# A change to a kernel

A Trainium2 kernel in raw Bass. Each change is traced through the code before it is run; then its result is given, and at the end why.

## The inputs

From the reference program:

~~~python
kernel_name = 'mk_prb_d1_jaxref_r4_e43d69'
_drawn_inputs = setup_inputs
def setup_inputs(seed: int=0):
    np.random.seed(seed)
    _w = jnp.asarray
    def _L0_attn_setup():
        import jax, jax.numpy as jnp
        import numpy as np
        import math
        D_MODEL = 256
        NUM_HEADS = 16
        D_HEAD = D_MODEL // NUM_HEADS
        N_FREQ = D_HEAD // 2 + 1
        COMPRESSION_RATIO = 0.5
        def _spectral_filter(t, mask):
            tf = jnp.fft.rfft(t, axis=-1)
            tf = tf * mask
            return jnp.fft.irfft(tf, n=t.shape[-1], axis=-1).astype(t.dtype)
        key = jax.random.key(seed)
        k_x, k_qkv, k_out, k_b, k_m = jax.random.split(key, 5)
        B, S = (2, 512)
        x = jax.random.normal(k_x, (B, S, D_MODEL), dtype=jnp.float32)
        w_qkv = jax.random.normal(k_qkv, (D_MODEL, 3 * D_MODEL), dtype=jnp.float32) / math.sqrt(D_MODEL)
        w_out = jax.random.normal(k_out, (D_MODEL, D_MODEL), dtype=jnp.float32) / math.sqrt(D_MODEL)
        b_out = jax.random.normal(k_b, (D_MODEL,), dtype=jnp.float32) * 0.01
        init_logit = math.log(COMPRESSION_RATIO / (1.0 - COMPRESSION_RATIO))
        mask_logits = init_logit + 0.1 * jax.random.normal(k_m, (N_FREQ,), dtype=jnp.float32)
        return {'x': x, 'w_qkv': w_qkv, 'w_out': w_out, 'b_out': b_out, 'mask_logits': mask_logits}
    _L0_attn_in = _L0_attn_setup()
    def _L0_ffn_setup():
        import jax, jax.numpy as jnp
        import numpy as np
        import math
        BETA = 0.9
        THRESHOLD = 1.0
        NUM_STEPS = 5
        ALPHA = 2.0
        @jax.custom_vjp
        def spike_fn(u):
            return (u > 0).astype(u.dtype)
        def _spike_fwd(u):
            return (spike_fn(u), u)
        def _spike_bwd(u, g):
            s = jnp.pi / 2.0 * ALPHA * u
            return (g * (ALPHA / 2.0) / (1.0 + s * s),)
        spike_fn.defvjp(_spike_fwd, _spike_bwd)
        key = jax.random.key(seed)
        k1, k2, k3 = jax.random.split(key, 3)
        n_embd = 256
        x = jax.random.normal(k1, (4, 512, n_embd), dtype=jnp.float32)
        W_fc = jax.random.normal(k2, (4 * n_embd, n_embd), dtype=jnp.float32) / math.sqrt(n_embd)
        W_proj = jax.random.normal(k3, (n_embd, 4 * n_embd), dtype=jnp.float32) / math.sqrt(4 * n_embd)
        return {'x': x, 'W_fc': W_fc, 'W_proj': W_proj}
    _L0_ffn_in = _L0_ffn_setup()
    _d = {'L0_attn_x': _L0_attn_in['x'], 'L0_attn_w_qkv': _L0_attn_in['w_qkv'], 'L0_attn_w_out': _L0_attn_in['w_out'], 'L0_attn_b_out': _L0_attn_in['b_out'], 'L0_attn_mask_logits': _L0_attn_in['mask_logits'], 'L0_ffn_W_fc': _L0_ffn_in['W_fc'], 'L0_ffn_W_proj': _L0_ffn_in['W_proj']}
    _x0 = _d['L0_attn_x']
    _d['L0_attn_x'] = jax.random.normal(jax.random.fold_in(jax.random.key(seed), 1), (2, 2048, 256), dtype=_x0.dtype)
    del _x0
    return _d
def setup_inputs(seed=0):
    import zlib
    import numpy as np
    out = dict(_drawn_inputs(seed))
    spreads = {}
    factors = {'L0_attn_b_out': 7.009, 'L0_attn_mask_logits': 35.705}
    for name, (base, spread) in spreads.items():
        noise = np.random.default_rng([zlib.crc32(name.encode()), seed]).standard_normal(out[name].shape)
        drawn = base * np.exp(spread * noise) if base else spread * noise
        out[name] = jnp.asarray(drawn.astype(out[name].dtype))
    for name, factor in factors.items():
        out[name] = (out[name] * factor).astype(out[name].dtype)
    return out
~~~

## The kernel

This version passes the check below.

~~~python
from contextlib import ExitStack
import numpy as np
import concourse.bass as bass
from concourse import mybir
P = 128
B, S, D = 2, 2048, 256
H, DH = 16, 16
F = 4 * D
NF = DH // 2 + 1
TOK = B * S
KC = D // P
NT = TOK // P
TB = S // P
BLK = 512
NB = TOK // BLK
KT = BLK // P
QB = 2 * H * DH // P
FC = F // P
HALF = S // 2
ROWS = 4 * DH + 2
UNITS = 2 * TB
STEPS = 2 * TB
LEAD = 8
FIRST_MAX = 2 * (UNITS - LEAD)
LAG = 2
FIRST = 6
PS = 4
QK_BANKS = 2
AHEAD = [0, 4, 8, 8]
USES = 5
STACK = 6 * 16
SIDE = 4 * DH
SPIKES = 5
BETA = 0.9
EPS = 1e-5
SCALE = float(DH) ** -0.5
F32 = mybir.dt.float32
F32R = mybir.dt.float32r
BF16 = mybir.dt.bfloat16
ALU = mybir.AluOpType
ACT = mybir.ActivationFunctionType
AX = mybir.AxisListType.X
def build(nc, x, wqk, wv, wout, bout, logits, wfc, wproj, basis, eye, out):
    with ExitStack() as ctx:
        def sb(name, shape, dt=F32):
            return ctx.enter_context(nc.sbuf_tensor(name, shape, dt))
        def sem(name):
            return ctx.enter_context(nc.semaphore(name))
        qk_dram = nc.dram_tensor("qk_scratch", [2, H, 2, DH, TOK], F32, kind="Internal").ap()
        zero_dram = nc.dram_tensor("zero_scratch", [2, S], F32, kind="Internal").ap()
        xnT = sb("xnT", [P, KC, TOK])
        v_all = sb("v_all", [P, NT, D])
        attn = sb("attn", [P, NT, D])
        counts = sb("counts", [P, NT, D], BF16)
        qst = [sb(f"qst{i}", [ROWS, S], F32R) for i in range(2)]
        kst = [sb(f"kst{i}", [ROWS, S], F32R) for i in range(2)]
        qup = sb("qup", [P, S], F32R)
        kup = [sb(f"kup{i}", [P, HALF], F32R) for i in range(2)]
        probs = sb("probs", [P, PS, HALF])
        vst = [sb(f"vst{i}", [P, TB, 32]) for i in range(2)]
        wfc_sb = sb("wfc_sb", [P, KC, F])
        wproj_sb = sb("wproj_sb", [P, FC, D])
        wout_sb = sb("wout_sb", [P, KC, D])
        bout_sb = sb("bout_sb", [P, D])
        ident = sb("ident", [P, P])
        relu_sb = sb("relu_sb", [P, FC, P])
        hid_sb = sb("hid_sb", [P, FC, P])
        y_sb = sb("y_sb", [P, D])
        lif = sb("lif", [P, 7, D])
        o_sb = sb("o_sb", [P, 2, TB // 2, 32])
        pmax = sb("pmax", [P, TB, 4])
        nmax = sb("nmax", [P, 8])
        shift = sb("shift", [P, 16])
        shiftT = sb("shiftT", [16, P])
        rden = sb("rden", [P, TB // 2])
        stats = sb("stats", [P, KT, 6])
        meanvar = sb("meanvar", [P, KT, 2])
        rstd = sb("rstd", [P, 5, KT])
        carrier = sb("carrier", [P, 2])
        filt = sb("filt", [P, 3, NF])
        x_in = attn[:, 0:2 * KT, :].rearrange("p (b k) d -> p b k d", b=2)
        x_norm = attn[:, 2 * KT:4 * KT, :].rearrange("p (b k) d -> p b k d", b=2)
        xb = probs[:, 0:2, :].rearrange("p b (c t) -> p b c t", c=KC)
        hilo = [t.rearrange("p (c t) -> p c t", c=2) for t in
                (probs[:, 2, :], probs[:, 3, :], relu_sb[:, :, :].rearrange("p f t -> p (f t)"),
                 hid_sb[:, :, :].rearrange("p f t -> p (f t)"))]
        early = counts[:, :, :].bitcast(F32).rearrange("p a b -> p (a b)")
        basis_sb = early[:, 0:NF * P].rearrange("p (f e) -> p f e", f=NF)
        at = NF * P
        wqk_raw = early[:, at:at + QB * D].rearrange("p (b d) -> p b d", b=QB)
        at += QB * D
        wqk_sb = early[:, at:at + KC * QB * P].rearrange("p (c e) -> p c e", c=KC)
        at += KC * QB * P
        wv_sb = early[:, at:at + KC * D].rearrange("p (c e) -> p c e", c=KC)
        at += KC * D
        filter_sb = early[:, at:at + P]
        assert at + 2 * P <= NT * D // 2
        filter_acc = [filter_sb, early[:, at + P:at + 2 * P]]
        x_end = [t[:, :, :].rearrange("p f t -> p (f t)").rearrange("p (k d) -> p k d", k=KT)
                 for t in (relu_sb, hid_sb)]
        attn_end = v_all[:, 0:2 * KT, :].rearrange("p (b k) d -> p b k d", b=2)
        attnT_end = v_all[:, 2 * KT:4 * KT, :].rearrange("p (b k) d -> p b (k d)", b=2)
        out_end = v_all[:, 4 * KT:6 * KT, :].rearrange("p (b k) d -> p b k d", b=2)
        ring = ctx.enter_context(nc.psum_tensor("ring", [P, 3, HALF], F32))
        banks = ctx.enter_context(nc.psum_tensor("banks", [P, 2, BLK], F32))
        po, misc = banks[:, 0, :], banks[:, 1, :]
        even_slot, max_slot, odd_slot = (ring[:, k, :] for k in range(3))
        end_slot = [even_slot, odd_slot]
        def score_slot(g):
            return ring[:, (4 * (g // 2) + 2 * (g % 2)) % 3, :]
        def unit_slot(g):
            return ring[:, (4 * (g // 2) + 2 * (g % 2) + 1) % 3, :]
        mx = max_slot.rearrange("p (c e) -> p c e", c=2)
        proj_end = [max_slot.rearrange("p (k d) -> p k d", k=KT),
                    banks[:, :, :].rearrange("p b (c d) -> p (b c) d", c=2)]
        ident_in = sem("ident_in")
        logits_in = sem("logits_in")
        const_in = sem("const_in")
        late_in = sem("late_in")
        preset = sem("preset")
        zero_out = sem("zero_out")
        filt_act = sem("filt_act")
        filt_dve = sem("filt_dve")
        fold_done = sem("fold_done")
        fold_taken = sem("fold_taken")
        x_landed = [sem(f"x_landed{i}") for i in range(2)]
        ln_step = sem("ln_step")
        var_ready = sem("var_ready")
        std_ready = sem("std_ready")
        ln_done = sem("ln_done")
        tr_done = sem("tr_done")
        xb_ready = sem("xb_ready")
        xnt_copied = sem("xnt_copied")
        qk_ready = sem("qk_ready")
        hi_ready = sem("hi_ready")
        lo_done = sem("lo_done")
        stored = [sem(f"stored{i}") for i in range(QB)]
        v_ready = sem("v_ready")
        v_taken = sem("v_taken")
        stack_in = [sem(f"stack_in{i}") for i in range(2)]
        blank_in = sem("blank_in")
        qup_in = [sem(f"qup_in{i}") for i in range(2)]
        kup_in = [sem(f"kup_in{i}") for i in range(2)]
        mx_ready = sem("mx_ready")
        mx_taken = sem("mx_taken")
        max_step = sem("max_step")
        shift_split = sem("shift_split")
        shift_in = sem("shift_in")
        score_ready = sem("score_ready")
        exp_done = sem("exp_done")
        pv_done = sem("pv_done")
        vst_ready = sem("vst_ready")
        po_taken = sem("po_taken")
        misc_full = sem("misc_full")
        misc_taken = sem("misc_taken")
        den_ready = sem("den_ready")
        normalised = sem("normalised")
        squared = sem("squared")
        lif_step = sem("lif_step")
        lif_done = sem("lif_done")
        end_x = [sem(f"end_x{i}") for i in range(2)]
        end_staged = sem("end_staged")
        end_spikes = sem("end_spikes")
        end_tr = sem("end_tr")
        end_trT = sem("end_trT")
        end_proj = sem("end_proj")
        end_base = sem("end_base")
        end_sum = sem("end_sum")
        end_out = [sem(f"end_out{i}") for i in range(2)]
        x_blocks = x.rearrange("b (n k p) d -> (b n) p k d", k=KT, p=P)
        out_blocks = out.rearrange("b (n k p) d -> (b n) p k d", k=KT, p=P)
        def use(i, k):
            return USES * i + 1 + k
        UP_A, SHIFT_1, UP_B, DOWN, SHIFT_0 = range(USES)
        def qk_psum(w):
            return banks[:, w % QK_BANKS, :]
        block = ctx.enter_context(nc.Block())
        @block.sync
        def _(sp):
            def load_x(t, p):
                sp.dma_start(x_in[:, p], x_blocks[t]).then_inc(x_landed[p], 16)
            load_x(0, 0)
            sp.dma_start(filt[:, 0, :], logits.partition_broadcast(P)).then_inc(logits_in, 16)
            sp.dma_start(ident[:], eye).then_inc(ident_in, 16)
            sp.dma_start(basis_sb, basis).then_inc(const_in, 16)
            sp.dma_start(wqk_raw, wqk).then_inc(const_in, 16)
            sp.dma_start(wv_sb, wv.rearrange("(c p) e -> p c e", p=P)).then_inc(const_in, 16)
            load_x(1, 1)
            sp.wait_ge(preset, 1)
            for r in range(2):
                for c in range(2):
                    sp.dma_start(zero_dram[r:r + 1, c * HALF:(c + 1) * HALF],
                                 probs[0:1, 3, :]).then_inc(zero_out, 16)
            def store_block(t):
                for w in range(QB):
                    g = w % 2
                    sp.wait_ge(lo_done, QB * t + w + 1 + QK_BANKS)
                    for part in range(2):
                        dst = qk_dram[w // 2, g * 8:(g + 1) * 8, part, :, bass.ds(t * BLK, BLK)]
                        sp.dma_start(dst, hilo[w][:, part, :]).then_inc(stored[w], 16)
            def load_stack(h, b):
                tok = slice(b * S, (b + 1) * S)
                for part in range(2):
                    for dup in range(2):
                        r = (2 * part + dup) * DH
                        sp.dma_start(qst[b][r:r + DH, :].bitcast(F32), qk_dram[0, h, part, :, tok]).then_inc(stack_in[b], 16)
                for dup in range(2):
                    r = dup * 2 * DH
                    src = qk_dram[1, h, :, :, tok].rearrange("r d t -> (r d) t")
                    sp.dma_start(kst[b][r:r + 2 * DH, :].bitcast(F32), src).then_inc(stack_in[b], 16)
            def load_upper_keys(h, b):
                for dup in range(2):
                    r = SIDE + dup * 2 * DH
                    src = qk_dram[1, h, :, :, b * S:(b + 1) * S].rearrange("r d (u c e) -> (r d) u c e", u=2, c=2)
                    sp.dma_start(kup[b][r:r + 2 * DH, :].rearrange("p (u e) -> p u e", u=2).bitcast(F32),
                                 src[:, :, 1, :]).then_inc(kup_in[b], 16)
            def load_upper_queries(h, b, half):
                cols = slice(half * HALF, (half + 1) * HALF)
                for part in range(2):
                    for dup in range(2):
                        r = SIDE + (2 * part + dup) * DH
                        src = qk_dram[0, h, part, :, b * S + half * HALF:b * S + (half + 1) * HALF]
                        sp.dma_start(qup[r:r + DH, cols].bitcast(F32), src).then_inc(qup_in[half], 16)
            def store_shift(n, b, half):
                sp.wait_ge(misc_taken, n[1] + 1)
                for r in range(2):
                    dst = qst[b][4 * DH + r:4 * DH + r + 1, half * HALF:(half + 1) * HALF]
                    sp.dma_start(dst.bitcast(F32), shiftT[8 * r:8 * r + 8, :]).then_inc(shift_in, 16)
            def next_x(t, p):
                sp.wait_ge(ln_done, t + 1)
                load_x(t + 2, p)
            with sp.Fori(0, NB // 4) as n:
                for p in range(2):
                    next_x(2 * n + p, p)
                    store_block(2 * n + p)
            for t in range(NB // 2, NB):
                if t < NB - 2:
                    next_x(t, t % 2)
                if t == NB // 2:
                    for w in range(QB):
                        sp.wait_ge(stored[w], 32 * (NB // 2 + 1))
                    sp.wait_ge(zero_out, 64)
                    load_stack(0, 0)
                    sp.dma_start(qst[0][4 * DH:ROWS, :].bitcast(F32), zero_dram).then_inc(blank_in, 16)
                    load_upper_keys(0, 0)
                    load_upper_queries(0, 0, 1)
                store_block(t)
                if t == NB // 2:
                    sp.dma_start(wfc_sb[:], wfc.rearrange("(c p) e -> p c e", p=P)).then_inc(late_in, 16)
                if t == NB // 2 + 1:
                    sp.dma_start(wproj_sb[:], wproj.rearrange("(c p) e -> p c e", p=P)).then_inc(late_in, 16)
                if t == NB // 2 + 2:
                    sp.dma_start(wout_sb[:], wout.rearrange("(c p) e -> p c e", p=P)).then_inc(late_in, 16)
                    sp.dma_start(bout_sb[:], bout.partition_broadcast(P)).then_inc(late_in, 16)
            store_shift((0, 0), 0, 0)
            for w in range(QB):
                sp.wait_ge(stored[w], 32 * (NB + 1))
            def head(h, b, last=False):
                i = 2 * h + b
                if not last:
                    sp.wait_ge(exp_done, STEPS * i + 2)
                    load_stack(h + b, 1 - b)
                    load_upper_keys(h + b, 1 - b)
                    load_upper_queries(h + b, 1 - b, 0)
                store_shift((None, use(i, SHIFT_1)), b, 1)
                if not last:
                    sp.wait_ge(mx_ready, FIRST_MAX + STEPS * i + LEAD)
                    load_upper_queries(h + b, 1 - b, 1)
                    store_shift((None, use(i, SHIFT_0)), 1 - b, 0)
            for h in range(H - 1):
                for b in range(B):
                    head(h, b)
            head(H - 1, 0)
            head(H - 1, 1, last=True)
            def end_load(t, p):
                sp.dma_start(x_end[p], x_blocks[t]).then_inc(end_x[p], 16)
            sp.wait_ge(misc_full, use(NT - 1, DOWN) + 1)
            end_load(0, 0)
            end_load(1, 1)
            def end_store(t, p):
                sp.wait_ge(end_sum, t + 3)
                sp.dma_start(out_blocks[t], out_end[:, p]).then_inc(end_out[p], 16)
            with sp.Fori(0, NB // 2 - 1) as n:
                for p in range(2):
                    t = 2 * n + p
                    sp.wait_ge(end_spikes, t + 1)
                    end_load(t + 2, p)
                    end_store(t, p)
            for t in range(NB - 2, NB):
                end_store(t, t % 2)
            for p in range(2):
                sp.wait_ge(end_out[p], 16 * (NB // 2 + 1))
        @block.gpsimd
        def _(pool):
            pool.memset(probs[0:1, 3, :], 0.0).then_inc(preset, 1)
            pool.wait_ge(preset, 1)
            pool.memset(lif[:, 4, :], 0.0).then_inc(preset, 1)
            for i in range(2):
                pool.wait_ge(preset, 2 + 3 * i)
                pool.memset(kst[i][4 * DH:ROWS, :].bitcast(F32), 1.0).then_inc(preset, 1)
                pool.wait_ge(preset, 3 + 3 * i)
                pool.memset(vst[i][:, :, DH:DH + 1], 1.0).then_inc(preset, 1)
                pool.wait_ge(preset, 4 + 3 * i)
                pool.memset(vst[i][:, :, DH + 1:32], 0.0).then_inc(preset, 1)
            pool.sem_inc(tr_done, 2)
            pool.sem_inc(xnt_copied, 2)
            pool.sem_inc(lo_done, QK_BANKS)
            pool.sem_inc(mx_taken, 2)
            pool.sem_inc(exp_done, 2)
            pool.sem_inc(pv_done, PS)
            for w in range(QB):
                pool.sem_inc(stored[w], 32)
            for s in range(2):
                pool.sem_inc(end_out[s], 16)
            pool.sem_inc(squared, 2)
            for free in (v_taken, lif_done):
                pool.sem_inc(free, 1)
            for free in (end_tr, end_trT, end_proj, end_sum):
                pool.sem_inc(free, 2)
            with pool.Fori(0, NB // 2) as n:
                for p in range(2):
                    t = 2 * n + p
                    pool.wait_ge(xb_ready, t + 1)
                    pool.tensor_copy(xnT[:, :, bass.ds(t * BLK, BLK)], xb[:, p]).then_inc(xnt_copied, 1)
            def stage_v(h, b, after):
                pool.wait_ge(pv_done, after)
                pool.tensor_copy(vst[b][:, :, 0:DH],
                                 v_all[:, b * TB:(b + 1) * TB, bass.ds(h * DH, DH)]).then_inc(vst_ready, 1)
            pool.wait_ge(v_taken, NB + 1)
            stage_v(0, 0, PS)
            mem, decayed, upd, acc, zeros, *spks = (lif[:, k, :] for k in range(7))
            LIF_LINKS = 4 * (SPIKES - 1) + 2
            def head(h, b, last=False):
                i = 2 * h + b
                if not last:
                    stage_v(h + b, 1 - b, STEPS * i + PS)
                for part, k in enumerate((UP_A, UP_B)):
                    c = slice(part * FC // 2, (part + 1) * FC // 2)
                    pool.wait_ge(misc_taken, use(i, k) + 1)
                    pool.tensor_tensor(hid_sb[:, c], relu_sb[:, c], relu_sb[:, c], ALU.mult).then_inc(squared, 1)
                n = LIF_LINKS * i
                pool.wait_ge(misc_taken, use(i, DOWN) + 1)
                pool.tensor_tensor(acc, zeros, zeros, ALU.add)
                pool.tensor_scalar(spks[0], y_sb[:], 1.0, None, ALU.is_gt)
                pool.tensor_scalar(decayed, y_sb[:], BETA, None, ALU.mult).then_inc(lif_step, 1)
                for step in range(1, SPIKES):
                    pool.wait_ge(lif_step, n + 1)
                    pool.tensor_tensor(upd, decayed, y_sb[:], ALU.add).then_inc(lif_step, 1)
                    pool.wait_ge(lif_step, n + 2)
                    pool.tensor_tensor(mem, upd, spks[(step + 1) % 2], ALU.subtract).then_inc(lif_step, 1)
                    pool.wait_ge(lif_step, n + 3)
                    pool.tensor_tensor(acc, acc, spks[(step + 1) % 2], ALU.add).then_inc(lif_step, 1)
                    pool.tensor_scalar(spks[step % 2], mem, 1.0, None, ALU.is_gt)
                    pool.tensor_scalar(decayed, mem, BETA, None, ALU.mult).then_inc(lif_step, 1)
                    n += 4
                pool.wait_ge(lif_step, n + 1)
                pool.tensor_tensor(acc, acc, spks[(SPIKES - 1) % 2], ALU.add).then_inc(lif_step, 1)
                pool.wait_ge(lif_step, n + 2)
                pool.tensor_tensor(carrier[:, 1:2], zeros[:, 0:1], zeros[:, 0:1], ALU.add)
                pool.tensor_copy(counts[:, bass.ds(i, 1), :].rearrange("p a d -> p (a d)"), acc).then_inc(lif_done, 1)
            for h in range(H - 1):
                for b in range(B):
                    head(h, b)
            head(H - 1, 0)
            head(H - 1, 1, last=True)
        @block.scalar
        def _(act):
            act.wait_ge(logits_in, 16)
            act.activation(filt[:, 1, :], filt[:, 0, :], ACT.Exp, scale=-1.0).then_inc(filt_act, 1)
            def deviation(t):
                act.wait_ge(var_ready, t + 1)
                act.activation(rstd[:, 1, :], rstd[:, 0, :], ACT.Sqrt).then_inc(std_ready, 1)
            def take_transposed(t, p):
                act.wait_ge(tr_done, t + 1 + 2)
                act.wait_ge(xnt_copied, t + 1)
                act.activation(xb[:, p], even_slot.rearrange("p (c e) -> p c e", c=KC),
                               ACT.Copy).then_inc(xb_ready, 1)
            def take_high(t):
                for w in range(QB):
                    act.wait_ge(qk_ready, QB * t + w + 1)
                    act.wait_ge(stored[w], 32 * (t + 1))
                    act.activation(hilo[w][:, 0, :].bitcast(F32R), qk_psum(w), ACT.Copy).then_inc(hi_ready, 1)
            def take_v(t):
                act.wait_ge(v_ready, t + 1)
                act.activation(v_all[:, bass.ds(t * KT, KT), :], odd_slot.rearrange("p (k d) -> p k d", k=KT),
                               ACT.Copy).then_inc(v_taken, 1)
            def take_shift(u, landed):
                act.wait_ge(misc_full, u + 1)
                act.wait_ge(shift_in, 32 * landed)
                act.activation(shiftT[:, :].bitcast(F32R), misc[0:16, 0:P], ACT.Copy).then_inc(misc_taken, 1)
            deviation(0)
            take_transposed(0, 0)
            act.wait_ge(fold_done, 1)
            act.activation(wqk_sb, odd_slot.rearrange("p (c e) -> p c e", c=KC), ACT.Copy).then_inc(fold_taken, 1)
            deviation(1)
            act.wait_ge(zero_out, 64)
            with act.Fori(0, NB // 4) as n:
                for p in range(2):
                    t = 2 * n + p
                    take_high(t)
                    take_transposed(t + 1, 1 - p)
                    deviation(t + 2)
                    take_v(t)
            for t in range(NB // 2, NB):
                take_high(t)
                if t < NB - 1:
                    take_transposed(t + 1, (t + 1) % 2)
                if t < NB - 2:
                    deviation(t + 2)
                if t == NB - 1:
                    take_shift(0, 0)
                take_v(t)
            def exponentials(g, s):
                act.wait_ge(score_ready, g + 1)
                act.wait_ge(pv_done, g + 1)
                act.activation(probs[:, s % PS, :], score_slot(g), ACT.Exp, scale=SCALE).then_inc(exp_done, 1)
            def head(h, b, last=False):
                i = 2 * h + b
                for s in range(FIRST, STEPS + FIRST):
                    if s in (10, 16):
                        k, part = (UP_A, 0) if s == 10 else (UP_B, 1)
                        act.wait_ge(misc_full, use(i, k) + 1)
                        act.wait_ge(squared, 2 * i + part + 1)
                        act.activation(relu_sb[:, part * FC // 2:(part + 1) * FC // 2, :],
                                       misc.rearrange("p (f t) -> p f t", f=FC // 2),
                                       ACT.Relu).then_inc(misc_taken, 1)
                    if s == 12:
                        take_shift(use(i, SHIFT_1), 2 * i + 1)
                    if s == 24:
                        act.wait_ge(misc_full, use(i, DOWN) + 1)
                        act.wait_ge(lif_done, i + 1)
                        act.activation(y_sb[:], misc[:, 0:D], ACT.Copy).then_inc(misc_taken, 1)
                    if s == 28 and not last:
                        take_shift(use(i, SHIFT_0), 2 * i + 2)
                    if s < STEPS or not last:
                        exponentials(STEPS * i + s, s)
            act.wait_ge(xnt_copied, NB + 2)
            for w in range(QB):
                act.wait_ge(stored[w], 32 * (NB + 1))
            for s in range(FIRST):
                exponentials(s, s)
            for h in range(H - 1):
                for b in range(B):
                    head(h, b)
            head(H - 1, 0)
            head(H - 1, 1, last=True)
            with act.Fori(0, NB // 2) as n:
                for p in range(2):
                    t = 2 * n + p
                    act.wait_ge(end_tr, t + 3)
                    act.wait_ge(end_proj, t + 1)
                    act.activation(attnT_end[:, p], end_slot[p], ACT.Copy).then_inc(end_trT, 1)
        @block.tensor
        def _(pe):
            def transpose_block(t, p):
                pe.wait_ge(ln_done, t + 1)
                for c in range(KC):
                    for k in range(KT):
                        mm = pe.transpose(even_slot[:, c * BLK + k * P:c * BLK + (k + 1) * P],
                                          x_norm[:, p, k, c * P:(c + 1) * P], ident[:])
                mm.then_inc(tr_done, 1)
            def fold_filter():
                pe.wait_ge(const_in, 48)
                pe.wait_ge(filt_dve, NF + 2)
                for w in range(QB):
                    for c in range(KC):
                        mm = pe.matmul(odd_slot[:, c * BLK + w * P:c * BLK + (w + 1) * P],
                                       wqk_raw[:, w, c * P:(c + 1) * P], filter_acc[(NF - 1) % 2],
                                       start=True, stop=True)
                mm.then_inc(fold_done, 1)
            def first_max(n):
                tile, chunk, c = n // 4, n % 4, n % 2
                pe.wait_ge(mx_taken, n + 1)
                pe.matmul(mx[:, c, :], qst[0][:, tile * P:(tile + 1) * P], kst[0][:, chunk * BLK:(chunk + 1) * BLK],
                          start=True, stop=True).then_inc(mx_ready, 1)
            def project_qk(t, p, n=None):
                pe.wait_ge(xb_ready, t + 1)
                for w in range(QB):
                    pe.wait_ge(lo_done, QB * t + w + 1)
                    for c in range(KC):
                        mm = pe.matmul(qk_psum(w), wqk_sb[:, c, w * P:(w + 1) * P], xb[:, p, c, :],
                                       start=(c == 0), stop=(c == KC - 1))
                        if c == KC - 1:
                            mm.then_inc(qk_ready, 1)
                        if n is not None:
                            first_max(n + 2 * w + c)
            def project_v(t, p, n=None, shift=lambda: None):
                pe.wait_ge(v_taken, t + 1)
                for k in range(KT):
                    for c in range(KC):
                        mm = pe.matmul(odd_slot[:, k * D:(k + 1) * D], xb[:, p, c, k * P:(k + 1) * P], wv_sb[:, c, :],
                                       start=(c == 0), stop=(c == KC - 1))
                        if k == KT - 1 and c == KC - 1:
                            mm.then_inc(v_ready, 1)
                        if n is not None:
                            first_max(n + 2 * k + c)
                    if k == KT // 2:
                        shift()
            def next_transpose(t, p):
                pe.wait_ge(xb_ready, t)
                transpose_block(t, p)
            pe.wait_ge(ident_in, 16)
            transpose_block(0, 0)
            fold_filter()
            pe.wait_ge(fold_taken, 1)
            with pe.Fori(0, NB // 4) as n:
                for p in range(2):
                    t = 2 * n + p
                    project_qk(t, p)
                    next_transpose(t + 1, 1 - p)
                    project_v(t, p)
            def first_shift():
                pe.wait_ge(shift_split, 1)
                pe.wait_ge(lo_done, QB * NB + QK_BANKS)
                pe.matmul(misc[0:16, 0:P], shift[:], ident[:], start=True, stop=True).then_inc(misc_full, 1)
            chunk = 0
            for t in range(NB // 2, NB):
                units = AHEAD[t - NB // 2]
                if units and not chunk:
                    pe.wait_ge(stack_in[0], STACK)
                    pe.wait_ge(blank_in, 16)
                    pe.wait_ge(preset, 8)
                project_qk(t, t % 2, chunk if units else None)
                if t < NB - 1:
                    next_transpose(t + 1, (t + 1) % 2)
                project_v(t, t % 2, chunk + 2 * QB if units > QB else None,
                          first_shift if t == NB - 1 else lambda: None)
                chunk += 2 * units
            def transpose_shift(n, u):
                pe.wait_ge(shift_split, n + 1)
                pe.wait_ge(misc_taken, u)
                pe.matmul(misc[0:16, 0:P], shift[:], ident[:], start=True, stop=True).then_inc(misc_full, 1)
            def maxima(g, unit, b):
                tile, part = unit // 2, unit % 2
                slot, toks = unit_slot(g), slice(tile * P, (tile + 1) * P)
                pe.matmul(slot[:, 0:BLK], qst[b][0:SIDE, toks], kst[b][0:SIDE, 2 * part * BLK:(2 * part + 1) * BLK],
                          start=True, stop=True)
                pe.matmul(slot[:, BLK:2 * BLK], qup[SIDE:2 * SIDE, toks], kup[b][SIDE:2 * SIDE, part * BLK:(part + 1) * BLK],
                          start=True, stop=True).then_inc(mx_ready, 1)
            def scores(g, s, b):
                half, kt = s // TB, s % TB
                for c in range(2):
                    q = half * HALF + c * BLK
                    mm = pe.matmul(score_slot(g)[:, c * BLK:(c + 1) * BLK], kst[b][:, kt * P:(kt + 1) * P],
                                   qst[b][:, q:q + BLK], start=True, stop=True)
                mm.then_inc(score_ready, 1)
            def times_v(g, s, b):
                half, kt = s // TB, s % TB
                quarters = probs[:, s % PS, :].rearrange("p (t j q) -> p j t q", j=4, q=32)
                pe.wait_ge(exp_done, g + 1 + 2)
                for j in range(4):
                    mm = pe.matmul(po[32 * j:32 * (j + 1), half * D:(half + 1) * D], vst[b][:, kt, :],
                                   quarters[:, j], start=(kt == 0), stop=(kt == TB - 1))
                mm.then_inc(pv_done, 1)
            def taken(g):
                return FIRST_MAX + 2 + g + 1
            def pair(h, b, s, last=False, beside=lambda: None):
                i = 2 * h + b
                g = STEPS * i + s
                ahead = s < LEAD or not last
                mb = b if s < LEAD else 1 - b
                sb_ = b if s < STEPS else 1 - b
                scored = s < STEPS or not last
                if s == LEAD and ahead:
                    pe.wait_ge(stack_in[mb], STACK * (h + 1 + b))
                    pe.wait_ge(kup_in[mb], 32 * (h + 1 + b))
                    pe.wait_ge(qup_in[0], 64 * (i + 1))
                if s == LEAD + TB and ahead:
                    pe.wait_ge(qup_in[1], 64 * (i + 2))
                if scored:
                    if s % STEPS == 0:
                        pe.wait_ge(shift_in, 32 * (2 * i + (3 if s else 1)))
                    if s == TB:
                        pe.wait_ge(shift_in, 32 * (2 * i + 2))
                    if g >= 2:
                        if s <= LEAD or not last:
                            pe.wait_ge(mx_taken, taken(g - 2))
                        else:
                            pe.wait_ge(exp_done, g + 1)
                    scores(g, s % STEPS, sb_)
                if ahead:
                    if g == 0:
                        pe.wait_ge(mx_taken, FIRST_MAX + 2)
                        pe.wait_ge(kup_in[0], 32)
                        pe.wait_ge(qup_in[1], 64)
                    pe.wait_ge(exp_done, g + 2)
                    maxima(g, (s - LEAD) % UNITS, mb)
                if scored:
                    if g >= 2 and (s <= LEAD or not last):
                        pe.wait_ge(mx_taken, taken(g - 1))
                    else:
                        pe.wait_ge(exp_done, g + 2)
                    scores(g + 1, (s + 1) % STEPS, sb_)
                beside()
                if ahead:
                    pe.wait_ge(exp_done, g + 3)
                    maxima(g + 1, (s + 1 - LEAD) % UNITS, mb)
                for v in (s - LAG, s - LAG + 1):
                    if v >= 0 and (v < STEPS or not last):
                        if v % TB == 0:
                            pe.wait_ge(po_taken, 2 * i + v // TB)
                            pe.wait_ge(vst_ready, i + 1 + v // STEPS)
                        times_v(STEPS * i + v, v % STEPS, b if v < STEPS else 1 - b)
            def up(f0, tok, last_of):
                for f in (f0, f0 + 1):
                    for c in range(KC):
                        mm = pe.matmul(misc[:, (f % 4) * P:(f % 4 + 1) * P], wfc_sb[:, c, f * P:(f + 1) * P],
                                       xnT[:, c, bass.ds(tok, P)], start=(c == 0), stop=(c == KC - 1))
                if last_of:
                    mm.then_inc(misc_full, 1)
            def down(f0, last_of):
                for f in (f0, f0 + 1):
                    mm = pe.matmul(misc[:, 0:D], hid_sb[:, f, :], wproj_sb[:, f, :],
                                   start=(f == 0), stop=(f == FC - 1))
                if last_of:
                    mm.then_inc(misc_full, 1)
            def head(h, b, last=False):
                i = 2 * h + b
                def beside(s):
                    if s in (6, 8):
                        if s == 6:
                            pe.wait_ge(misc_taken, use(i, UP_A))
                        up(s - 6, i * P, s == 8)
                    if s == 10:
                        transpose_shift(2 * i + 1, use(i, SHIFT_1))
                    if s in (12, 14):
                        if s == 12:
                            pe.wait_ge(misc_taken, use(i, UP_B))
                        up(s - 8, i * P, s == 14)
                    if s in (16, 18, 20, 22):
                        if s == 16:
                            pe.wait_ge(misc_taken, use(i, DOWN))
                        pe.wait_ge(squared, 2 * i + 2 + (1 if s < 20 else 2))
                        down(s - 16, s == 22)
                    if s == 26 and not last:
                        transpose_shift(2 * i + 2, use(i, SHIFT_0))
                for s in range(FIRST, STEPS + FIRST, 2):
                    pair(h, b, s, last, lambda: beside(s))
            for n in range(chunk, 2 * (UNITS - LEAD)):
                first_max(n)
            pe.wait_ge(v_taken, NB + 1)
            pe.wait_ge(late_in, 64)
            pe.wait_ge(xnt_copied, NB + 2)
            for s in range(0, FIRST, 2):
                pair(0, 0, s)
            for h in range(H - 1):
                for b in range(B):
                    head(h, b)
            head(H - 1, 0)
            head(H - 1, 1, last=True)
            def end_transpose(t, p):
                pe.wait_ge(end_staged, t + 1)
                pe.wait_ge(end_trT, t + 1)
                for c in range(KC):
                    for k in range(KT):
                        mm = pe.transpose(end_slot[p][:, c * BLK + k * P:c * BLK + (k + 1) * P],
                                          attn_end[:, p, k, c * P:(c + 1) * P], ident[:])
                mm.then_inc(end_tr, 1)
            def end_project(t, p):
                pe.wait_ge(end_trT, t + 3)
                pe.wait_ge(end_sum, t + 1)
                for k in range(KT):
                    for c in range(KC):
                        mm = pe.matmul(proj_end[p][:, k, :],
                                       attnT_end[:, p, c * BLK + k * P:c * BLK + (k + 1) * P], wout_sb[:, c, :],
                                       start=(c == 0), stop=(c == KC - 1))
                mm.then_inc(end_proj, 1)
            end_transpose(0, 0)
            with pe.Fori(0, NB // 2 - 1) as n:
                for p in range(2):
                    t = 2 * n + p
                    end_transpose(t + 1, 1 - p)
                    end_project(t, p)
            end_transpose(NB - 1, 1)
            end_project(NB - 2, 0)
            end_project(NB - 1, 1)
        @block.vector
        def _(dve):
            LN_LINKS = 7
            def normalise(t, n, p):
                base = LN_LINKS * t
                dve.wait_ge(x_landed[p], 16 * (n + 1))
                for k in range(KT):
                    last = dve.bn_stats(stats[:, k, :], x_in[:, p, k, :])
                last.then_inc(ln_step, 1)
                dve.wait_ge(ln_step, base + 1)
                dve.memset(carrier[:, 0:1], 0.0)
                for k in range(KT):
                    last = dve.bn_aggr(meanvar[:, k, :], stats[:, k, :])
                last.then_inc(ln_step, 1)
                dve.wait_ge(ln_step, base + 2)
                dve.tensor_scalar(rstd[:, 0, :], meanvar[:, :, 1], EPS, None, ALU.add).then_inc(var_ready, 1)
                dve.wait_ge(std_ready, t + 1)
                dve.reciprocal(rstd[:, 2, :], rstd[:, 1, :]).then_inc(ln_step, 1)
                dve.wait_ge(ln_step, base + 3)
                dve.tensor_tensor(rstd[:, 3, :], rstd[:, 2, :], rstd[:, 2, :], ALU.mult).then_inc(ln_step, 1)
                dve.wait_ge(ln_step, base + 4)
                dve.tensor_tensor(rstd[:, 4, :], rstd[:, 3, :], rstd[:, 0, :], ALU.mult).then_inc(ln_step, 1)
                dve.wait_ge(ln_step, base + 5)
                dve.tensor_scalar(rstd[:, 3, :], rstd[:, 4, :], -0.5, 1.5, ALU.mult, ALU.add).then_inc(ln_step, 1)
                dve.wait_ge(ln_step, base + 6)
                dve.tensor_tensor(rstd[:, 4, :], rstd[:, 3, :], rstd[:, 2, :], ALU.mult).then_inc(ln_step, 1)
                dve.wait_ge(ln_step, base + 7)
                dve.wait_ge(tr_done, t + 1)
                for k in range(KT):
                    last = dve.tensor_scalar(x_norm[:, p, k, :], x_in[:, p, k, :], meanvar[:, k, 0:1],
                                             rstd[:, 4, k:k + 1], ALU.subtract, ALU.mult)
                last.then_inc(ln_done, 1)
            def build_filter():
                dve.wait_ge(filt_act, 1)
                dve.tensor_scalar(filt[:, 2, :], filt[:, 1, :], 1.0, None, ALU.add).then_inc(filt_dve, 1)
                dve.wait_ge(filt_dve, 1)
                dve.reciprocal(filt[:, 0, :], filt[:, 2, :]).then_inc(filt_dve, 1)
                dve.wait_ge(filt_dve, 2)
                dve.wait_ge(const_in, 48)
                for f in range(NF):
                    to, gate = filter_acc[f % 2], filt[:, 0, f:f + 1]
                    if f == 0:
                        dve.tensor_scalar(to, basis_sb[:, f, :], gate, None, ALU.mult).then_inc(filt_dve, 1)
                    else:
                        dve.wait_ge(filt_dve, f + 2)
                        dve.scalar_tensor_tensor(out=to, in0=basis_sb[:, f, :], scalar=gate, in1=filter_acc[1 - f % 2],
                                                 op0=ALU.mult, op1=ALU.add).then_inc(filt_dve, 1)
            def first_max(n):
                tile, chunk = n // 4, n % 4
                dve.wait_ge(mx_ready, n + 1)
                dve.tensor_reduce(pmax[:, tile, chunk:chunk + 1], mx[:, n % 2, :], AX, ALU.max).then_inc(mx_taken, 1)
            def unit_max(g, s):
                unit = (s - LEAD) % UNITS
                tile, first = unit // 2, 2 * (unit % 2)
                dve.wait_ge(mx_ready, FIRST_MAX + g + 1)
                dve.tensor_reduce(pmax[:, tile, first:first + 2],
                                  unit_slot(g).rearrange("p (c e) -> p c e", c=2), AX, ALU.max).then_inc(mx_taken, 1)
            def low_parts(t, n=None):
                for w in range(QB):
                    if n is not None:
                        for c in range(2):
                            first_max(n + 2 * w + c)
                    dve.wait_ge(hi_ready, QB * t + w + 1)
                    dve.tensor_tensor(hilo[w][:, 1, :].bitcast(F32R), qk_psum(w), hilo[w][:, 0, :],
                                      ALU.subtract).then_inc(lo_done, 1)
            def split_shift(link, n, half, chunks=None):
                if link == 0:
                    dve.wait_ge(mx_taken, chunks + 2)
                    dve.tensor_reduce(nmax[:], pmax[:, half * 8:half * 8 + 8, :], AX, ALU.max,
                                      negate=True).then_inc(max_step, 1)
                if link == 1:
                    dve.wait_ge(max_step, 2 * n + 1)
                    dve.tensor_copy(shift[:, 0:8].bitcast(F32R), nmax[:]).then_inc(max_step, 1)
                if link == 2:
                    dve.wait_ge(max_step, 2 * n + 2)
                    dve.tensor_tensor(shift[:, 8:16].bitcast(F32R), nmax[:], shift[:, 0:8],
                                      ALU.subtract).then_inc(shift_split, 1)
            normalise(0, 0, 0)
            build_filter()
            normalise(1, 0, 1)
            with dve.Fori(0, NB // 4) as n:
                for p in range(2):
                    t = 2 * n + p
                    low_parts(t)
                    normalise(t + 2, n + 1, p)
            chunk = 0
            for t in range(NB // 2, NB):
                units = AHEAD[t - NB // 2]
                low_parts(t, chunk if units else None)
                if t < NB - 2:
                    normalise(t + 2, t // 2 + 1, t % 2)
                if t == NB - 1:
                    for link in range(3):
                        split_shift(link, 0, 0, 2 * TB)
                if units > QB:
                    for n in range(chunk + 2 * QB, chunk + 2 * units):
                        first_max(n)
                chunk += 2 * units
            for n in range(chunk, 2 * (UNITS - LEAD)):
                first_max(n)
            def take_output(h, b, half):
                n = 2 * (2 * h + b) + half
                dve.wait_ge(pv_done, (n + 1) * TB + PS)
                dve.transpose(o_sb[:, half, :, :].rearrange("p t e -> p (t e)"),
                              po[:, half * D:(half + 1) * D]).then_inc(po_taken, 1)
            def normalise_output(h, b, half):
                n = 2 * (2 * h + b) + half
                dve.wait_ge(po_taken, n + 1)
                dve.reciprocal(rden[:], o_sb[:, half, :, DH]).then_inc(den_ready, 1)
                dve.wait_ge(den_ready, n + 1)
                first = b * TB + half * (TB // 2)
                dve.tensor_tensor(attn[:, first:first + TB // 2, bass.ds(h * DH, DH)], o_sb[:, half, :, 0:DH],
                                  rden[:, :].rearrange("p (t a) -> p t a", a=1).broadcast_to([P, TB // 2, DH]),
                                  ALU.mult).then_inc(normalised, 1)
            for s in range(FIRST):
                unit_max(s, s)
            def head(h, b, last=False):
                i = 2 * h + b
                for s in range(FIRST, STEPS + FIRST):
                    g = STEPS * i + s
                    if s == TB + LAG:
                        take_output(h, b, 0)
                    if s == STEPS + LAG:
                        take_output(h, b, 1)
                    if s < LEAD or not last:
                        unit_max(g, s)
                    for half, start in ((1, LEAD), (0, LEAD + TB)):
                        if half or not last:
                            if s == start:
                                split_shift(0, 2 * i + 2 - half, half, FIRST_MAX + g)
                            if s == start + 1:
                                split_shift(1, 2 * i + 2 - half, half)
                                split_shift(2, 2 * i + 2 - half, half)
                    if s == TB + LAG:
                        normalise_output(h, b, 0)
                    if s == STEPS + LAG:
                        normalise_output(h, b, 1)
            for h in range(H - 1):
                for b in range(B):
                    head(h, b)
            head(H - 1, 0)
            head(H - 1, 1, last=True)
            def end_stage(t, p):
                dve.wait_ge(end_tr, t + 1)
                dve.tensor_copy(attn_end[:, p], attn[:, bass.ds(t * KT, KT), :]).then_inc(end_staged, 1)
            def end_base_of(t, n, p):
                dve.wait_ge(end_x[p], 16 * (n + 1))
                dve.wait_ge(end_out[p], 16 * n + 16)
                dve.scalar_tensor_tensor(out=out_end[:, p], in0=counts[:, bass.ds(t * KT, KT), :],
                                         scalar=1.0 / SPIKES, in1=x_end[p],
                                         op0=ALU.mult, op1=ALU.add).then_inc(end_spikes, 1)
                dve.wait_ge(end_spikes, t + 1)
                dve.tensor_tensor(out_end[:, p], out_end[:, p],
                                  bout_sb[:, :].rearrange("p (k d) -> p k d", k=1).broadcast_to([P, KT, D]),
                                  ALU.add).then_inc(end_base, 1)
            def end_add(t, p):
                dve.wait_ge(end_base, t + 1)
                dve.wait_ge(end_proj, t + 3)
                dve.tensor_tensor(out_end[:, p], proj_end[p], out_end[:, p], ALU.add).then_inc(end_sum, 1)
            dve.wait_ge(normalised, 2 * NT)
            dve.wait_ge(pv_done, STEPS * NT + PS)
            end_stage(0, 0)
            end_stage(1, 1)
            dve.wait_ge(late_in, 64)
            dve.wait_ge(lif_done, NT)
            with dve.Fori(0, NB // 2 - 1) as n:
                for p in range(2):
                    t = 2 * n + p
                    end_base_of(t, n, p)
                    end_stage(t + 2, p)
                    end_add(t, p)
            end_base_of(NB - 2, NB // 2 - 1, 0)
            end_add(NB - 2, 0)
            dve.wait_ge(lif_done, NT + 1)
            end_base_of(NB - 1, NB // 2 - 1, 1)
            end_add(NB - 1, 1)
def filter_basis():
    e = np.arange(DH)
    one = np.zeros((NF, DH, DH))
    for f in range(NF):
        weight = 1.0 if f in (0, DH // 2) else 2.0
        one[f] = weight / DH * np.cos(2 * np.pi * f * (e[:, None] - e[None, :]) / DH)
    full = np.zeros((P, NF, P), np.float32)
    for g in range(P // DH):
        full[g * DH:(g + 1) * DH, :, g * DH:(g + 1) * DH] = one.transpose(1, 0, 2)
    return full
def kernel(L0_attn_x, L0_attn_w_qkv, L0_attn_w_out, L0_attn_b_out, L0_attn_mask_logits, L0_ffn_W_fc, L0_ffn_W_proj):
    import concourse.bacc as bacc
    from concourse.bass_utils import run_bass_kernel_spmd
    w_qkv = np.asarray(L0_attn_w_qkv)
    wqk = w_qkv[:, 0:2 * D].T.reshape(QB, P, D).transpose(1, 0, 2)
    arrays = {
        "x": np.asarray(L0_attn_x),
        "wqk": wqk,
        "wv": w_qkv[:, 2 * D:3 * D],
        "wout": np.asarray(L0_attn_w_out),
        "bout": np.asarray(L0_attn_b_out),
        "logits": np.asarray(L0_attn_mask_logits),
        "wfc": np.asarray(L0_ffn_W_fc).T,
        "wproj": np.asarray(L0_ffn_W_proj).T,
        "basis": filter_basis(),
        "eye": np.eye(P, dtype=np.float32),
    }
    arrays = {name: np.ascontiguousarray(a) for name, a in arrays.items()}
    nc = bacc.Bacc("TRN2", target_bir_lowering=False, num_devices=1, dynamic_dma_scratch_size=2048)
    args = {
        name: nc.dram_tensor(name, a.shape, mybir.dt.from_np(a.dtype), kind="ExternalInput").ap()
        for name, a in arrays.items()
    }
    out = nc.dram_tensor("out", (B, S, D), F32, kind="ExternalOutput").ap()
    build(nc, out=out, **args)
    r = run_bass_kernel_spmd(nc, [arrays], core_ids=[0])
    return r.results[0]["out"]
~~~

## The check

Each version is built for the chip and then run in the instruction-level simulator with its race detector on. The run must end, and the outputs must be finite and agree with the reference within bounds. A version can fail by a data race, a semaphore race, a deadlock, NaN or inf, wrong values, a read of memory that it has not written, or a refusal by the build. The simulator fills memory that was never written with NaN and refuses most reads of bytes that still belong to an earlier tile.

## Change 1, to the kernel above

~~~diff
--- before.py
+++ after.py
@@ -107,9 +107,9 @@
         even_slot, max_slot, odd_slot = (ring[:, k, :] for k in range(3))
         end_slot = [even_slot, odd_slot]
         def score_slot(g):
-            return ring[:, (4 * (g // 2) + 2 * (g % 2)) % 3, :]
+            return ring[:, (4 * (g // 2) + g % 2) % 3, :]
         def unit_slot(g):
-            return ring[:, (4 * (g // 2) + 2 * (g % 2) + 1) % 3, :]
+            return ring[:, (4 * (g // 2) + 2 + g % 2) % 3, :]
         mx = max_slot.rearrange("p (c e) -> p c e", c=2)
         proj_end = [max_slot.rearrange("p (k d) -> p k d", k=KT),
                     banks[:, :, :].rearrange("p b (c d) -> p (b c) d", c=2)]
@@ -573,25 +573,23 @@
                     if s == TB:
                         pe.wait_ge(shift_in, 32 * (2 * i + 2))
                     if g >= 2:
-                        if s <= LEAD or not last:
-                            pe.wait_ge(mx_taken, taken(g - 2))
-                        else:
-                            pe.wait_ge(exp_done, g + 1)
+                        pe.wait_ge(exp_done, g + 2)
                     scores(g, s % STEPS, sb_)
+                    if g == 0:
+                        pe.wait_ge(mx_taken, FIRST_MAX + 2)
+                    elif s <= LEAD or not last:
+                        pe.wait_ge(mx_taken, taken(g - 2))
+                    elif s == LEAD + 2:
+                        pe.wait_ge(mx_taken, taken(g - 3))
+                    scores(g + 1, (s + 1) % STEPS, sb_)
+                beside()
                 if ahead:
                     if g == 0:
-                        pe.wait_ge(mx_taken, FIRST_MAX + 2)
                         pe.wait_ge(kup_in[0], 32)
                         pe.wait_ge(qup_in[1], 64)
-                    pe.wait_ge(exp_done, g + 2)
+                    else:
+                        pe.wait_ge(mx_taken, taken(g - 1))
                     maxima(g, (s - LEAD) % UNITS, mb)
-                if scored:
-                    if g >= 2 and (s <= LEAD or not last):
-                        pe.wait_ge(mx_taken, taken(g - 1))
-                    else:
-                        pe.wait_ge(exp_done, g + 2)
-                    scores(g + 1, (s + 1) % STEPS, sb_)
-                beside()
                 if ahead:
                     pe.wait_ge(exp_done, g + 3)
                     maxima(g + 1, (s + 1 - LEAD) % UNITS, mb)
~~~

### Trace

1. The diff by hunk.
   - Hunk 1: `score_slot` offset becomes `g % 2`, and `unit_slot` offset becomes `2 + g % 2`. Both index `ring`, three slots of two PSUM banks each.
   - Hunk 2, first score: for g >= 2 it now waits `exp_done, g + 2`.
   - Hunk 2, second score: it moves up beside the first, with three `mx_taken` branches.
   - Hunk 2, `beside()`: it now stands before the first `maxima`.
   - Hunk 2, first `maxima`: `exp_done, g + 2` is replaced by `mx_taken, taken(g - 1)`. At g == 0 only the two load waits stay.
   - Hunk 2, second `maxima`: unchanged.

2. Slot map. With g even and m = g/2, 4m mod 3 equals m mod 3. So S(g) is slot m, S(g+1) is m+1, U(g) is m+2, and U(g+1) is m+3 = m.
   - m=0: 0,1,2,0. m=1: 1,2,0,1. m=2: 2,0,1,2.
   - The issue order S,S,U,U is a rotation through three slots, so each write's previous user is the write three places earlier.
   - `exponentials` and `unit_max` call the same two functions, so readers follow the map.

3. Is S(g) safe? Three places earlier is S(g-1), for example S(2) in slot 1 after S(1). Its reader is exp g-1. `pool.sem_inc(exp_done, 2)` presets 2, so `exp_done >= g + 2` means exps 0..g-1 are finished. At g=2 the wait is 4, which is exps 0 and 1. For g=0 slot 0 is `even_slot`, last read by `take_transposed`. `pe.wait_ge(xnt_copied, NB + 2)` follows all those copies, because Pool copies only after `xb_ready`.

4. Is S(g+1) safe? Its predecessor is U(g-2): S(3) takes slot 2 after U(0). `taken(g-2)` is FIRST_MAX+2+g-1. FIRST_MAX first-maxima plus the preset 2 plus g-1 unit maxima covers units 0..g-2. At g=0, S(1) takes slot 1, `max_slot`, and `mx_taken, FIRST_MAX + 2` says every first maximum was read.

5. Is U(g) safe without the exp wait? Its predecessor is U(g-1): U(2) takes slot 0 after U(1). `taken(g-1)` covers that reader. At g=0 the slot is 2, `odd_slot`, last read by `take_v`, and `pe.wait_ge(v_taken, NB + 1)` stands ahead of the pairs. U(g+1) follows S(g) in slot m, and `exp_done, g + 3` covers exp g.

6. The last head drops units from s=8. Let pair s=6 have base m0: S(6)=m0, S(7)=m0+1, U(6)=m0+2, U(7)=m0.
   - s=8: S(8)=m0+1 follows S(7), with exp 7 waited. S(9)=m0+2 follows U(6), and `s <= LEAD` gives taken(g-2), unit 6.
   - s=10: S(10)=m0+2 follows S(9), with exp 9 waited. S(11)=m0 follows U(7), and `elif s == LEAD + 2` waits taken(g-3), unit 7.
   - s=12: S(13) is slot m0+1, previously S(8). `exp_done, g + 2` covers exp 11 and all before it, so no further wait is needed. Later pairs repeat this down to s=30.
   - At s >= 32 neither `scored` nor `ahead` holds.

7. Can the second score hang the pair? S(g+1) needs unit g-2, whose `maxima` was issued in the previous pair. On VectorE `take_output` at s=18 precedes `unit_max(18)` and needs pv through step 15. Pair 16 issues times_v 14 and 15. Pair 18 needs units 16 and 17 only, both ahead of that `take_output` on the queue. Pair 20 needs unit 18, free by then. The case s=34 is the same, with times_v 30 and 31 issued in pair 32.

8. Can the earlier `beside` hang? At s=10 `transpose_shift(2 * i + 1, ...)` needs `shift_split`. VectorE splits after `unit_max` of s=9, and `maxima` 9 was issued in pair 8. Maxima 10 is not needed. At s=26 the split follows s=25, issued in pair 24. Had the split needed the current pair's unit, this would lock; it does not.

9. Misc counts, with the first shift making `misc_taken` 1.
   - beside(6) waits 5i+1. ScalarE's relu at s=10 waits `misc_full` from beside(8), then runs before exp 10.
   - beside(10) waits 5i+2, that relu, which follows exp 9. S(9) was issued in pair 8.
   - beside(12) waits 5i+3, taken at s=12 after exp 11; S(11) is in pair 10.
   - beside(16) waits 5i+4, the relu at s=16 after exp 15; S(15) is in pair 14.
   - beside(26) waits 5i+5, the copy at s=24, fed by beside(22).
   - `squared` waits depend on those relus and Pool.

10. Does ScalarE get its `probs` buffer? exp g waits `pv_done, g + 1` with preset 4, so times_v through g-4. U(g+1) waits exp g, needing times_v g-4. The previous pair issued g-4 and g-3. At s=16, exp 16 needs times_v 12, from pair 14.

11. Do input loads still follow their readers? `load_stack` after `exp_done, STEPS * i + 2` overwrites buffers of the previous head. Exp 32i-1 read S(32i-1), issued in pair s=30 of that head. Maxima on those `qst`/`kst`/`kup` stopped at its s=7, and half-0 `qup` reads at s=23, both earlier in the TensorE queue. The Trainium skill's TensorE page states that matmuls start and complete in program order, so those reads are over. Upper half 1 of `qup` waits `mx_ready` through s=7, unchanged. `stack_in`, `kup_in`, `qup_in` waits at s=8 and s=24 still stand at the top of the pair; at g=0 the two load waits precede the first `maxima`.

12. Accumulation: `scores` and `maxima` are single start/stop matmuls in 512-column halves, one bank each. The Trainium skill's PSUM page says a first matmul clears bits over its own bank only. The `down` group lives in `misc`, a bank outside `ring`, so reordering cannot break its sum.

13. The changed semaphore targets are all "at least" waits on `exp_done` and `mx_taken`, counters with one running producer each after the presets (ScalarE's and VectorE's compute), so no new increment can meet them early. The tail reuses `ring` after `normalised` and `pv_done` are full, which implies all exps; unit maxima precede on VectorE itself.

14. Weighing: no fault was found. The riskiest new access is S(11) of the last head, which lands on U(7)'s slot after the units stop. It is closed by `pe.wait_ge(mx_taken, taken(g - 3))`. The version is expected to pass.

Verdict before the run: it passes the check (chance of passing: 95 in 100).

### Result

The version passed the check. It also gave the right result on a Trainium2 chip.

## Why change 1 passed

A near version failed with a data race:

~~~text
PsumBankConflict: PSUM bank conflict (core 0): PE WRITE(ring) and the earlier DVE READ(ring) both use PSUM bank 2, partitions 0-31, and nothing orders them: the earlier instruction is DVE instruction #1618 and engine PE is only synchronized with DVE instructions through #1617.
Prior Instruction I-22688 : DVE TensorReduce wait:S[mx_ready]>=1048 out=[dt.float32@pmax_set+62:[[64, 128], [1, 2]]] in=[dt.float32@ring_set+1024:[[3072, 128], [512, 2], [1, 512]]] op=AluOpType.max axis=AxisListType.X  update:S[mx_taken]++1
[cut]
~~~

From that version to this one:

~~~diff
--- before.py
+++ after.py
@@ -580,4 +580,6 @@
                     elif s <= LEAD or not last:
                         pe.wait_ge(mx_taken, taken(g - 2))
+                    elif s == LEAD + 2:
+                        pe.wait_ge(mx_taken, taken(g - 3))
                     scores(g + 1, (s + 1) % STEPS, sb_)
                 beside()
~~~

The place that could most easily break is the last head, where units stop after s=7 while scores keep rotating through the three ring slots. Up to then each write reuses the slot of the write three places earlier, and `exp_done, g + 2`, `taken(g - 2)`, `taken(g - 1)` and `exp_done, g + 3` cover those readers.

The near version's message names the exposed reader. `S[mx_ready]>=1048` is 48 + 999 + 1, so it is unit 999: i=31, s=7. Its input at `ring_set+1024` is slot 1, as (4·499 + 2 + 1) mod 3 = 1. The message does not print the write. It is likely the first half of `scores(g + 1, ...)` at g=1002: score 1003 has (4·501 + 1) mod 3 = 1, the same slot.

At s=8, `taken(g - 2)` reaches only unit 998, which fits PE being synchronized through #1617 when the read is #1618. At s=10, `exp_done` says nothing of VectorE.

The added `elif s == LEAD + 2` waits `taken(g - 3)` = `taken(999)` = 1050, which includes unit 999. The rule is in the message and in the Trainium skill's PSUM page: two engines on one bank and quadrant need an order. The near version's behaviour on a chip is not run.

The trace in hindsight. Step 6 decided it: it followed the last head past the stop of the units, placed S(11) on U(7)'s slot, and found the `taken(g-3)` wait. Step 14 named the same access as the riskiest. The near version's race falls there, at unit 999 and likely score 1003. The recounts agree: exps 0..g-1 under `exp_done, g + 2`, units 0..g-2 under `taken(g-2)`, and the misc targets 5i+1 to 5i+5. The pass settles, for the simulator, the doubts of steps 7 to 10 about a hang from the earlier second score and `beside()`; the chip run gave the right result as well.

To carry over. When PSUM slots are re-rotated among several writers, trace the last trips where one writer stops: the slot's previous user changes, and its reader may be an engine that none of the remaining waits covers.
